# A change to a kernel

A Trainium2 kernel in raw Bass. Each change is traced through the code before it is run; then its result is given, and at the end why.

## The inputs

The reference program's inputs, by name, type and shape:

~~~text
x: float32 [6250, 64]
src: int32 [200000]
dst: int32 [200000]
edge_attr_64: float32 [200000, 64]
edge_weight: float32 [200000]
L0_gnn_weights: float32 [5]
L0_gnn_Wgcn: float32 [64, 64]
L0_gnn_bgcn: float32 [64]
L0_gnn_Wsage_s: float32 [64, 64]
L0_gnn_Wsage_n: float32 [64, 64]
L0_gnn_bsage: float32 [64]
L0_gnn_gin_eps: float32 []
L0_gnn_Wgin: float32 [64, 64]
L0_gnn_bgin: float32 [64]
L0_gnn_Wgc1: float32 [64, 64]
L0_gnn_Wgc2: float32 [64, 64]
L0_gnn_bgc: float32 [64]
L0_gnn_Wedge: float32 [64, 64]
L0_gnn_bedge: float32 [64]
~~~

## The kernel

This version passes the check below. Parts that the changes do not touch are left out, as marked.

~~~python
from contextlib import ExitStack
import concourse.bass as bass
import numpy as np
from concourse import mybir
F32 = mybir.dt.float32
BF16 = mybir.dt.bfloat16
I32 = mybir.dt.int32
U32 = mybir.dt.uint32
ALU = mybir.AluOpType
ACT = mybir.ActivationFunctionType
AX = mybir.AxisListType
P = 128
N, D = 6250, 64
E = 200000
TILES = 8
CHUNK = P * TILES
CHUNKS = -(-E // CHUNK)
LAST_START = E - CHUNK
LAST_OLD = (CHUNKS - 1) * CHUNK - LAST_START
UNROLL = 4
STEPS = CHUNKS // UNROLL
EARLY = 20
LATE = CHUNKS - EARLY
LATE_STEPS = LATE // UNROLL
WINDOW = 48
WINDOWS = -(-N // WINDOW)
NT = -(-N // P)
NPAD = P * NT
# ... lines 29 to 40 stand in the diff
    with ctx:
        def sb(name, shape, dt=F32):
            return ctx.enter_context(nc.sbuf_tensor(name, shape, dt))
        def pb(name, shape):
            return ctx.enter_context(nc.psum_tensor(name, shape, F32))
        def sem(name):
            return ctx.enter_context(nc.semaphore(name))
        table = nc.dram_tensor("node_table", [NPAD, TROW], F32, kind="Internal").ap()
        LOW, HIGH = P, CHUNKS - P
        groups = ((0, P), (1, HIGH))
        sums = sb("sums", [P, 2, SUMS])
# ... lines 52 to 55 left out
        row_w = area[:, 4 * CHUNK:6 * CHUNK].rearrange("p (g e) -> p g e", g=2)
        attr = sb("attr", [P, UNROLL, TILES, D])
        FEATS, HOTS = UNROLL * TILES * BLOCK, UNROLL * TILES * 3 * WINDOW
        ring = sb("ring", [P, FEATS + HOTS])
        feat = ring[:, 0:FEATS].rearrange("p (u j b) -> p u j b", u=UNROLL, b=BLOCK)
# ... lines 61 to 66 stand in the diff
        unfit = sb("unfit", [P, 2])
        unfit_any = sb("unfit_any", [P, 1])
        fits = sb("fits", [P, 1])
        base = sb("base", [P, 2])
        base_row = sb("base_row", [1, CHUNKS], I32)
        passes = sb("passes", [1, 1], I32)
        e_src = sb("e_src", [P, CHUNKS + UNROLL, TILES], U32)
        e_dst = sb("e_dst", [P, CHUNKS, TILES])
        e_win = sb("e_win", [P, CHUNKS, TILES], BF16)
# ... lines 76 to 101 stand in the diff
        inv_count = sb("inv_count", [P, NT])
        table_sb = sb("table_sb", [P, NT, TROW])
        idx = sb("idx", [P, UNROLL, TILES], U32)
        wroot = sb("wroot", [P, UNROLL, TILES])
# ... lines 106 to 109 left out
        sizes = (2 * TILES * D, TILES * D, TILES * 3 * WINDOW, CHUNK, TILES * NT)
        ends = np.cumsum(sizes).tolist()
        early = sb("early", [P, ends[-1]])
        feat_e, attr_e, hot_e, high_e, low_e = (early[:, b - n:b] for b, n in zip(ends, sizes))
# ... lines 114 to 120 stand in the diff
        eps_sb = sb("eps_sb", [P, 1])
        eps_ln = sb("eps_ln", [P, 1])
        gin_scale = sb("gin_scale", [P, 1])
        W_node = sb("W_node", [D + 1, D])
        W_sum = sb("W_sum", [P, D])
        W_pair = sb("W_pair", [P, 2, D])
        h_node = parts_h[:, :].rearrange("p (t d) -> p t d", d=D)
        h = ring[:, 0:NT * D].rearrange("p (t d) -> p t d", d=D)
        h_tmp = ring[:, NT * D:(NT + 4 * GROUP) * D].rearrange("p (k t d) -> p k t d", k=4, d=D)
        squares = attr_flat[:, 0:2 * GROUP * D].rearrange("p (s t d) -> p s t d", s=2, d=D)
        mean = sb("mean", [P, NT])
# ... lines 132 to 146 stand in the diff
        dve_chain, pass_step = sem("dve_chain"), sem("pass_step")
        pool_chain = sem("pool_chain")
        unfit_ready, unfit_counted = sem("unfit_ready"), sem("unfit_counted")
# ... lines 150 to 162 stand in the diff
        attr_loaded = [sem(f"attr_loaded{u}") for u in range(UNROLL)]
        hot_made, wroot_ready, hots_ready = sem("hot_made"), sem("wroot_ready"), sem("hots_ready")
        summed_in = sem("summed_in")
        relu_ready = sem("relu_ready")
        chunk_product = sem("chunk_product")
        early_idx_loaded, early_gathered = sem("early_idx_loaded"), sem("early_gathered")
        src_all_loaded, attr_e_loaded = sem("src_all_loaded"), sem("attr_e_loaded")
        distance_ready, high_ready = sem("distance_ready"), sem("high_ready")
        roots_product, early_chain, early_copied = sem("roots_product"), sem("early_chain"), sem("early_copied")
        early_summed, early_hots_ready = sem("early_summed"), sem("early_hots_ready")
        early_relu_ready, early_product, early_added = sem("early_relu_ready"), sem("early_product"), sem("early_added")
        added = sem("added")
        weights_mixed = sem("weights_mixed")
        out_product, out_taken = sem("out_product"), sem("out_taken")
        centred, squared, var_ready, root_ready = sem("centred"), sem("squared"), sem("var_ready"), sem("root_ready")
        out_ready, stored = sem("out_ready"), sem("stored")
# ... lines 179 to 187 stand in the diff
            return flip_ps[(q - 1) % 2].rearrange("p (j c) -> p j c", j=4)[:, :, 0:n]
        def first_windows(eng, c, n):
            return nc.values_load_multi_w_load_instructions(
                base_row[0:1, bass.ds(c, n)], engines=(eng.engine,), min_val=0, max_val=N - 1,
                skip_runtime_bounds_check_because="destinations are nodes")[1]
        def window_at(first, v):
            return nc.s_assert_within(first + v * WINDOW, 0, NPAD,
                                      skip_runtime_bounds_check_because="first is 0 in all passes but the first")
# ... lines 196 to 205 left out
        ROWS_LOADED = 4 * 16
        def node_rows(t, rows):
# ... lines 208 to 210 left out
            rest = N - full * NT
            return ((v[0:cut], rows[0:cut]), (v[cut:full], rows[cut:full]),
                    (t[full * NT:N, :].rearrange("(p t) d -> p t d", p=1), rows[full:full + 1, 0:rest]))
        X_LOADED = 3 * 16
        @block.sync
        def _(sp):
            sp.dma_start(early_idx.bitcast(I32), src[0:EARLY * CHUNK].rearrange(
                "(c p j) -> p c j", p=P, j=TILES)).then_inc(early_idx_loaded, 16)
            load_rows(sp, dst, raw_dst, dst_loaded)
            load_rows(sp, src, raw_src, src_loaded)
# ... lines 221 to 232 stand in the diff
            sp.wait_ge(base_stored, 1)
            n_pass = sp.value_load(passes[0:1, 0:1], min_val=1, max_val=WINDOWS)
            with sp.Fori(0, n_pass) as v:
                def load_attributes(i, u):
                    start = (i * UNROLL + u + EARLY) * CHUNK
                    if u == UNROLL - 1:
                        start = nc.s_assert_within(
                            start - (i // (LATE_STEPS - 1)) * ((CHUNKS - 1) * CHUNK - LAST_START), min_val=0,
                            max_val=LAST_START, skip_runtime_bounds_check_because="the last chunk is moved back")
                    sp.wait_ge(relu_ready, v * LATE + i * UNROLL + u + 1)
                    sp.dma_start(attr[:, u, :, :].rearrange("p j d -> p (j d)"),
                                 edge_attr[bass.ds(start, CHUNK), :].rearrange(
                                     "(p j) d -> p (j d)", p=P)).then_inc(attr_loaded[u], 16)
                with sp.Fori(0, EARLY) as i:
# ... lines 247 to 253 stand in the diff
                            sp.wait_ge(early_relu_ready, v * EARLY + i + 1)
                            sp.dma_start(attr_e.rearrange("p j d -> p (j d)"),
                                         edge_attr[bass.ds(i * CHUNK, CHUNK), :].rearrange(
                                             "(p j) d -> p (j d)", p=P)).then_inc(attr_e_loaded, 16)
# ... lines 258 to 260 left out
            full, rest = N // NT, N % NT
# ... lines 262 to 275 left out
        def _(pool):
            nc.gpsimd.memset(ident[:], 0.0).then_inc(pool_chain, 1)
            nc.gpsimd.memset(row_far[:], 0.0).then_inc(pool_chain, 1)
            nc.gpsimd.memset(ones[:], 1.0).then_inc(consts, 1)
            pool.wait_ge(pool_chain, 2)
            nc.gpsimd.affine_select(out=ident[:], in_=ident[:], compare_op=ALU.not_equal, fill=1.0, base=0,
                                    pattern=[[-1, P]], channel_multiplier=1).then_inc(consts, 1)
            nc.gpsimd.affine_select(out=row_far[:, 0:LAST_OLD], in_=row_far[:, 0:LAST_OLD], compare_op=ALU.not_equal,
                                    fill=FAR, base=-(HIGH - 1), pattern=[[0, LAST_OLD]],
# ... lines 285 to 292 stand in the diff
                    nc.gpsimd.indirect_dma_start(
                        out=early_x[:, c, j], out_offset=None, in_=x,
                        in_offset=bass.IndirectOffsetOnAxis(ap=early_idx[:, c, j:j + 1], axis=0),
                    ).then_inc(early_gathered, 16)
                if c == 0:
                    nc.gpsimd.iota(root_part[:, NT:NT + 1], [[0, 1]], base=0, channel_multiplier=1,
                                   allow_small_or_imprecise_dtypes=True).then_inc(consts, 1)
                    nc.gpsimd.iota(minus_mid[:], [[0, 1]], base=-(NT // 2), channel_multiplier=-NT,
                                   allow_small_or_imprecise_dtypes=True).then_inc(consts, 1)
                    nc.gpsimd.memset(table_sb[:, :, D:TROW], 0.0).then_inc(pad_x, 1)
# ... lines 303 to 306 left out
            n_pass = pool.value_load(passes[0:1, 0:1], min_val=1, max_val=WINDOWS)
# ... lines 308 to 320 left out
        def _(act):
            load_rows(act, edge_weight, row_w, w_loaded)
            for k, W in enumerate((Wgcn, Wsage_s, Wsage_n, Wgin, Wgc1, Wgc2, Wedge)):
                for half in range(2):
                    act.dma_start(W_in[half * D:(half + 1) * D, k, :], W).then_inc(small_loaded, 16)
            for k, b in enumerate((bgcn, bsage, bgin, bgc, bedge)):
# ... lines 327 to 332 stand in the diff
                    act.wait_ge(src_loaded, ROWS_LOADED)
                    for g, n in groups:
                        nc.scalar.copy(row_src[0:n, g], raw_src[0:n, g]).then_inc(rows_ready, 1)
                for g, n in groups:
                    for half in range(TILES // 4):
# ... lines 338 to 391 stand in the diff
                            act.wait_ge(early_summed, v * EARLY + i + 1)
                            nc.scalar.activation(feat_e[:, :, 0:D], attr_e, ACT.Relu).then_inc(early_relu_ready, 1)
                with act.Fori(0, EARLY) as i:
                    act.wait_ge(src_all_loaded, (v * EARLY + i + 1) * 16)
                    nc.scalar.activation(high_e, src_all, ACT.Square, bias=minus_mid[:]).then_inc(distance_ready, 1)
                    act.wait_ge(early_product, v * EARLY + i + 1)
                    nc.scalar.copy(feat_e[:, :, D:2 * D], early_x[:, i]).then_inc(early_copied, 1)
# ... lines 399 to 404 stand in the diff
                    nc.scalar.activation(squares[:, g % 2], h[:, g * GROUP:(g + 1) * GROUP], ACT.Square).then_inc(squared, 1)
                if g > 0:
                    tiles = slice((g - 1) * GROUP, g * GROUP)
                    act.wait_ge(var_ready, g)
                    nc.scalar.activation(deg_root[:, tiles], var[:, tiles], ACT.Sqrt, bias=eps_ln[:], scale=1.0 / D
                                         ).then_inc(root_ready, 1)
        @block.vector
        def _(dve):
            chain = [0]
            def link(ins):
# ... lines 415 to 427 stand in the diff
            for g, n in groups:
                nc.vector.tensor_reduce(out=least[0:n, g:g + 1], in_=raw_dst[0:n, g], axis=AX.X, op=ALU.min)
                last = nc.vector.tensor_reduce(out=most[0:n, g:g + 1], in_=raw_dst[0:n, g], axis=AX.X, op=ALU.max)
            link(last)
            link(nc.vector.tensor_tensor(out=unfit[:], in0=most[:], in1=least[:], op=ALU.subtract))
            link(nc.vector.tensor_scalar(unfit[:], unfit[:], WINDOW - 0.5, None, ALU.is_gt))
            nc.vector.tensor_reduce(out=unfit_any[:], in_=unfit[:], axis=AX.X, op=ALU.max).then_inc(unfit_ready, 1)
# ... lines 435 to 440 left out
            nc.vector.scalar_tensor_tensor(out=row_dst[0:HIGH, 1], in0=raw_dst[0:HIGH, 1], scalar=base[0:HIGH, 1:2],
                                           in1=row_far[0:HIGH], op0=ALU.subtract, op1=ALU.add).then_inc(base_ready, 1)
            dve.wait_ge(base_flipped, 1)
            nc.vector.tensor_copy(base_row[:], misc_ps[0:1, P:P + CHUNKS]).then_inc(base_stored, 1)
            q = 0
            for g, n in groups:
                for half in range(TILES // 4):
                    q += 1
# ... lines 449 to 502 stand in the diff
            lo, hi = slice(0, D), slice(D, P)
            def scaled(to, of, by):
                return nc.vector.tensor_scalar(to, of, by, None, ALU.mult)
            def plus(to, of, by):
# ... lines 507 to 516 left out
            link(plus(W_node[D:D + 1], b_in[D:D + 1, 1], mix_sb[D:D + 1, 1:2]))
            plus(W_node[lo], W_in[lo, GC1], mix_sb[lo, 3:4])
            link(plus(W_node[D:D + 1], b_in[D:D + 1, 2], mix_sb[D:D + 1, 2:3]))
            nc.vector.tensor_tensor(out=W_node[lo], in0=W_node[lo], in1=ident[lo, 0:D], op=ALU.add)
# ... lines 521 to 536 stand in the diff
            nc.vector.tensor_copy(table_sb[:, :, D:D + 1], inv_root[:, :].unsqueeze(2)).then_inc(table_ready, 1)
            dve.wait_ge(sums_zeroed, 2)
# ... lines 539 to 545 stand in the diff
                        c = i * UNROLL + u + EARLY
                        it = v * LATE + i * UNROLL + u
                        turn = v * LATE_STEPS + i + 1
# ... lines 549 to 552 left out
                        dve.wait_ge(gathered[u], turn * (16 * TILES))
                        nc.vector.tensor_tensor(out=wroot[:, u], in0=e_w[:, c], in1=feat[:, u, :, 2 * D],
                                                op=ALU.mult).then_inc(wroot_ready, 1)
# ... lines 556 to 560 left out
                    def add(u):
# ... lines 562 to 577 left out
                    if early:
                        first, = first_windows(dve, i, 1)
# ... lines 580 to 582 left out
                def add_sums(acc, first, done):
                    to = bass.ds(window_at(first, v), WINDOW)
# ... lines 585 to 599 left out
                    def then(ins):
                        steps[0] += 1
                        ins.then_inc(early_chain, 1)
                        dve.wait_ge(early_chain, count + steps[0])
# ... lines 604 to 627 left out
            def combine(g):
                tiles, s = slice(g * GROUP, (g + 1) * GROUP), g % 2
# ... lines 630 to 642 left out
            def scale(g):
                tiles = slice(g * GROUP, (g + 1) * GROUP)
# ... lines 645 to 647 left out
            for g in range(GROUPS + 1):
                if g < GROUPS:
                    combine(g)
                if g > 0:
                    tiles = slice((g - 1) * GROUP, g * GROUP)
                    dve.wait_ge(squared, g)
                    nc.vector.tensor_reduce(out=var[:, tiles], in_=squares[:, (g - 1) % 2], axis=AX.X, op=ALU.add).then_inc(var_ready, 1)
                if g > 1:
                    scale(g - 2)
            scale(GROUPS - 1)
        @block.tensor
        def _(pe):
# ... lines 660 to 666 stand in the diff
            for g, n in groups:
                last = nc.tensor.transpose(misc_ps[0:1, P + g * P:P + g * P + n], base[0:n, g:g + 1], ident[0:n, 0:n])
            last.then_inc(base_flipped, 1)
            q = 0
            for k, rows in enumerate((row_dst, row_w, row_src)):
                if k == 1:
                    pe.wait_ge(w_loaded, ROWS_LOADED)
                for g, n in groups:
# ... lines 675 to 677 left out
                    for half in range(TILES // 4):
# ... lines 679 to 681 left out
                        elif q > DST_FLIPS + 2:
                            pe.wait_ge(flip_used, q - 2 - DST_FLIPS)
                        for j in range(4):
                            last = nc.tensor.transpose(flip_ps[(q - 1) % 2][:, j * P:j * P + n],
                                                       v[0:n, 4 * half + j], ident[0:n, 0:n])
# ... lines 687 to 729 stand in the diff
                        last = nc.tensor.matmul(to[:, 0:3 * WINDOW], features[:, j, 0:2 * D],
                                                hots[:, j].rearrange("p k n -> p (k n)"),
# ... lines 732 to 737 stand in the diff
                            last = nc.tensor.matmul(root_ps[:, j * (NT + 1):(j + 1) * (NT + 1)],
                                                    high_e[:, j:CHUNK:TILES], root_part[:, :], start=True, stop=True)
                        last.then_inc(roots_product, 1)
                    for u in range(UNROLL):
# ... lines 742 to 745 left out
                        segment_sums(acc_ps[u % 2], feat[:, u], hot[:, u]).then_inc(chunk_product, 1)
                        if early and u == 1:
                            pe.wait_ge(early_relu_ready, v * EARLY + i + 2)
                            pe.wait_ge(early_hots_ready, v * EARLY + i + 1)
                            pe.wait_ge(early_added, (v * EARLY + i + 1) * 3)
                            segment_sums(acc_e, feat_e, hot_e).then_inc(early_product, 1)
                with pe.Fori(0, EARLY) as i:
                    late_step(i, True)
                with pe.Fori(EARLY, LATE_STEPS) as i:
# ... lines 755 to 761 stand in the diff
                for k, to, W in ((0, sum_ps[g % 2], W_sum[:, :]), (1, pair_ps[g % 2], W_pair[:, :, :].rearrange("p a d -> p (a d)"))):
                    for n in range(GROUP):
                        t = g * GROUP + n
                        last = nc.tensor.matmul(to[:, n], sums[:, k, t:t + (P - 1) * NT + 1:NT], W, start=True, stop=True)
                last.then_inc(out_product, 1)
# ... lines 767 to 783 left out
~~~

## The check

Each version is built for the chip and then run in the instruction-level simulator with its race detector on. The run must end, and the outputs must be finite and agree with the reference within bounds. A version can fail by a data race, a semaphore race, a deadlock, NaN or inf, wrong values, a read of memory that it has not written, or a refusal by the build. The simulator fills memory that was never written with NaN and refuses most reads of bytes that still belong to an earlier tile.

## Change 1, to the kernel above

~~~diff
--- before.py
+++ after.py
@@ -29,12 +29,13 @@
 SUMS = NPAD + WINDOW
 TROW = D + 4
 BLOCK = D + TROW
-DEG_CHUNKS = 2
-DEG_SLOTS = 4
+BITS = WINDOW.bit_length()
+SHIFTED = NT + NT
+PAD = 1 << (BITS - 1)
 FAR = 1.0e6
 EPS = 1e-5
 GROUP = 7
-assert CHUNKS == STEPS * UNROLL and EARLY % UNROLL == 0 and EARLY <= LATE_STEPS and NT >= WINDOW and NT % GROUP == 0 and UNROLL == 2 * DEG_CHUNKS
+assert CHUNKS == STEPS * UNROLL and EARLY % UNROLL == 0 and EARLY <= LATE_STEPS and NT >= WINDOW and NT % GROUP == 0 and 2 * PAD > WINDOW
 def build(nc, x, src, dst, edge_attr, edge_weight, mix, Wgcn, bgcn, Wsage_s, Wsage_n, bsage,
           gin_eps, Wgin, bgin, Wgc1, Wgc2, bgc, Wedge, bedge, out):
     ctx = ExitStack()
@@ -61,6 +62,8 @@
         hot = ring[:, FEATS:FEATS + HOTS].rearrange("p (u j k n) -> p u j k n", u=UNROLL, k=3, n=WINDOW)
         attr_flat = attr[:, :, :, :].rearrange("p u j b -> p (u j b)")
         row_far = ring[:, SUMS + 12 * D:SUMS + 12 * D + CHUNK]
+        kept = ring[:, 0:CHUNK]
+        signs = ring[:, CHUNK:2 * CHUNK]
         row_dst = attr_flat[:, 0:2 * CHUNK].rearrange("p (g e) -> p g e", g=2)
         least = sb("least", [P, 2])
         most = sb("most", [P, 2])
@@ -76,26 +79,32 @@
         scratch = sb("scratch", [P, CHUNKS * TILES])
         e_tmp = scratch[:, :].rearrange("p (c j) -> p c j", j=TILES)
         e_w = sb("e_w", [P, CHUNKS, TILES])
-        assert NT * D * 2 == CHUNKS * TILES * 4
         parts_h = sb("parts_h", [P, NT * D])
-        w_parts = parts_h[:, :].bitcast(BF16).rearrange("p (c j k) -> p c j k", j=TILES, k=4)
         ident = sb("ident", [P, P])
         ones = sb("ones", [P, P])
         iota_b = sb("iota_b", [P, NT], BF16)
         minus_mid = sb("minus_mid", [P, 1])
         at = SUMS + 12 * D + CHUNK
-        iota_t = ring[:, at:at + WINDOW * DEG_CHUNKS * TILES // 2].bitcast(BF16).rearrange("p (n j) -> p n j", n=WINDOW)
-        at += WINDOW * DEG_CHUNKS * TILES // 2
         assert FEATS <= SUMS and at + EARLY * TILES <= FEATS + HOTS
         early_idx = ring[:, at:at + EARLY * TILES].bitcast(U32).rearrange("p (c j) -> p c j", j=TILES)
         win_off = sb("win_off", [P, 1])
         zero = sb("zero", [P, 1])
-        w_stage = sb("w_stage", [P, DEG_SLOTS, DEG_CHUNKS, TILES, 4], BF16)
-        hot_b = scratch[:, :].bitcast(BF16)[:, 0:DEG_SLOTS * WINDOW * DEG_CHUNKS * TILES].rearrange(
-            "p (s n j) -> p s n j", s=DEG_SLOTS, n=WINDOW)
-        deg_sum = ring[:, 0:SUMS]
-        deg_node = scratch[:, 0:2 * 4 * NT].rearrange("p (k t) -> p k t", t=NT)
-        deg_max = sb("deg_max", [P, NT, 2])
+        at = 2 * CHUNK
+        def piece(n):
+            nonlocal at
+            at += n
+            return ring[:, at - n:at]
+        slots, cuts, row_starts = piece(WINDOW), piece(WINDOW + 1), piece(P + 2)
+        at_least = piece(2 * (P + 2)).rearrange("p (g n) -> p g n", g=2)
+        row_hot = piece(2 * (P + 2)).rearrange("p (g n) -> p g n", g=2)
+        signed = piece(2 * (WINDOW + 1)).rearrange("p (g n) -> p g n", g=2)
+        at_node, row_no, rest, bit, bit_off = piece(2), piece(2), piece(2), piece(2 * BITS), piece(2 * BITS)
+        bit, bit_off = (t.rearrange("p (k g) -> p k g", g=2) for t in (bit, bit_off))
+        window_deg = piece(2 * 2 * 2 * (PAD + SHIFTED)).rearrange("p (s g k n) -> p s g k n", s=2, g=2, k=2)
+        unmoved = piece(2 * 2 * SHIFTED).rearrange("p (g k n) -> p g k n", g=2, k=2)
+        assert at <= SUMS
+        deg_node = scratch[:, 0:2 * NT].rearrange("p (k t) -> p k t", t=NT)
+        deg_max = sb("deg_max", [P, 2, NT])
         deg_root = sb("deg_root", [P, NT])
         root_part = sb("root_part", [P, NT + 1])
         inv_root = root_part[:, 0:NT]
@@ -114,7 +123,8 @@
         feat_e, attr_e, low_e = (t.rearrange("p (j n) -> p j n", j=TILES) for t in (feat_e, attr_e, low_e))
         hot_e = hot_e.rearrange("p (j k n) -> p j k n", j=TILES, k=3)
         src_all = high_e.bitcast(I32)
-        xT = early[0:D + 1, 0:2 * GROUP * P].rearrange("p (s c) -> p s c", s=2)
+        xT = sb("xT", [D + 1, P])
+        x_tile = sb("x_tile", [P, D])
         W_in = ring[:, SUMS:SUMS + 7 * D].rearrange("p (k d) -> p k d", d=D)
         b_in = ring[0:D + 1, SUMS + 7 * D:SUMS + 12 * D].rearrange("p (k d) -> p k d", d=D)
         mix_sb = sb("mix_sb", [P, 5])
@@ -132,15 +142,16 @@
         var = sb("var", [P, NT])
         psum = pb("psum", [P, 8 * 512])
         bank = [psum[:, k * 512:(k + 1) * 512] for k in range(8)]
-        acc_ps, flip_ps, misc_ps, node_ps, deg_ps = bank[0:2], bank[2:4], bank[4], bank[5:7], bank[0:2] + bank[5:7]
+        acc_ps, flip_ps, misc_ps, x_ps, node_ps = bank[0:2], bank[2:4], bank[4], bank[2][0:D, 0:P], bank[3][:, 0:D]
         acc_e, root_ps = bank[7], bank[4]
-        x_ps = [psum[0:D, s * 1024:s * 1024 + GROUP * P] for s in range(2)]
+        w_ps = psum[:, 0:1024], psum[:, 5 * 512:7 * 512]
+        deg_ps = bank[7][:, 0:2 * NT].rearrange("p (k t) -> p k t", t=NT)
         sum_ps = [psum[:, s * 2048:s * 2048 + GROUP * D].rearrange("p (t c) -> p t c", c=D) for s in range(2)]
         pair_ps = [psum[:, s * 2048 + 512:s * 2048 + 512 + GROUP * 2 * D].rearrange("p (t c) -> p t c", c=2 * D)
                    for s in range(2)]
         dst_loaded, src_loaded, w_loaded = sem("dst_loaded"), sem("src_loaded"), sem("w_loaded")
         far_ready, pad_x, pair_zeroed, sums_zeroed = sem("far_ready"), sem("pad_x"), sem("pair_zeroed"), sem("sums_zeroed")
-        ones_part, deg_zeroed, zero_ready = sem("ones_part"), sem("deg_zeroed"), sem("zero_ready")
+        zero_ready = sem("zero_ready")
         x_loaded, small_loaded = sem("x_loaded"), sem("small_loaded")
         consts = sem("consts")
         gathers_begun, windows_set = sem("gathers_begun"), sem("windows_set")
@@ -150,13 +161,13 @@
         base_ready, base_flipped, base_stored = sem("base_ready"), sem("base_flipped"), sem("base_stored")
         rows_ready, flipped, flip_used = sem("rows_ready"), sem("flipped"), sem("flip_used")
         dst_flip_used = sem("dst_flip_used")
-        w_high, w_split = sem("w_high"), sem("w_split")
-        w_staged, src_wrapped = sem("w_staged"), sem("src_wrapped")
-        deg_summed, deg_turned = sem("deg_summed"), sem("deg_turned")
-        hot_b_ready, deg_product, deg_added = sem("hot_b_ready"), sem("deg_product"), sem("deg_added")
+        src_wrapped, w_lifted = sem("src_wrapped"), sem("w_lifted")
+        cuts_set, signs_summed = sem("cuts_set"), sem("signs_summed")
+        deg_chain, windows_moved = sem("deg_chain"), sem("windows_moved")
+        deg_product, deg_added = sem("deg_product"), sem("deg_added")
         root_in, root_out = sem("root_in"), sem("root_out")
         table_ready, table_stored = sem("table_ready"), sem("table_stored")
-        x_flipped, x_flip_used, ones_row = sem("x_flipped"), sem("x_flip_used"), sem("ones_row")
+        tile_taken, x_flipped, x_flip_used, ones_row = sem("tile_taken"), sem("x_flipped"), sem("x_flip_used"), sem("ones_row")
         node_product, node_taken = sem("node_product"), sem("node_taken")
         staged = sem("staged")
         gathered = [sem(f"gathered{u}") for u in range(UNROLL)]
@@ -179,9 +190,10 @@
         FLIPS = 3 * 2 * (TILES // 4)
         DST_FLIPS = FLIPS // 3
         GROUPS = NT // GROUP
+        ALONE = NT - LATE_STEPS
+        def node_tile(i):
+            return ALONE + i
         block = ctx.enter_context(nc.Block())
-        flat_w, flat_tmp = e_w[:, :, :].rearrange("p c j -> p (c j)"), scratch[:, :]
-        parts = w_parts[:, :, :, :].rearrange("p c j k -> p (c j) k")
         def flip_place(t, g, n, half):
             return t[:, g * P:g * P + n, 4 * half:4 * half + 4].rearrange("p c j -> p j c")
         def flip_of(q, n):
@@ -221,12 +233,6 @@
             sp.wait_ge(pad_x, 2)
             for of, to in node_rows(x, table_sb[:, :, 0:D]):
                 sp.dma_start(to, of).then_inc(x_loaded, 16)
-            sp.wait_ge(deg_summed, 1)
-            for k in range(DEG_CHUNKS):
-                for part in range(4):
-                    row = 32 * k + part
-                    sp.dma_start(deg_node[:, 4 * k + part, :],
-                                 deg_sum[row:row + 1, 0:NPAD].rearrange("k (p t) -> k p t", t=NT)).then_inc(deg_turned, 16)
             sp.wait_ge(table_ready, 1)
             sp.dma_start(table.rearrange("(p t) d -> p (t d)", p=P),
                          table_sb[:, :, :].rearrange("p t d -> p (t d)")).then_inc(table_stored, 16)
@@ -247,7 +253,6 @@
                     for u in range(UNROLL):
                         load_attributes(i, u)
                         if u == 1:
-                            sp.wait_ge(node_taken, GROUPS)
                             sp.wait_ge(roots_product, v * EARLY + i + 1)
                             sp.dma_start(src_all, src[bass.ds(i * CHUNK, CHUNK)].rearrange("(a e) -> a e", a=1)
                                          .to_broadcast([P, CHUNK])).then_inc(src_all_loaded, 16)
@@ -285,8 +290,9 @@
                                     channel_multiplier=1).then_inc(far_ready, 1)
             nc.gpsimd.iota(iota_b[:], [[1, NT]], base=0, channel_multiplier=0,
                            allow_small_or_imprecise_dtypes=True).then_inc(consts, 1)
-            nc.gpsimd.iota(iota_t[:], [[1, WINDOW], [0, DEG_CHUNKS * TILES]], base=0, channel_multiplier=0,
-                           allow_small_or_imprecise_dtypes=True).then_inc(consts, 1)
+            for t, step, n in ((slots, 1, WINDOW), (cuts, 1, WINDOW + 1), (row_starts, NT, P + 2)):
+                nc.gpsimd.iota(t, [[step, n]], base=0, channel_multiplier=0,
+                               allow_small_or_imprecise_dtypes=True).then_inc(consts, 1)
             pool.wait_ge(early_idx_loaded, 16)
             for c in range(EARLY):
                 for j in range(TILES):
@@ -327,6 +333,9 @@
                 act.dma_start(b_in[D:D + 1, k, :], b.rearrange("(a d) -> a d", a=1)).then_inc(small_loaded, 16)
             act.dma_start(mix_sb[:, :], mix.rearrange("(a k) -> a k", a=1).to_broadcast([P, 5])).then_inc(small_loaded, 16)
             act.dma_start(eps_sb[:, :], gin_eps.to_broadcast([P, 1])).then_inc(small_loaded, 16)
+            act.wait_ge(w_loaded, ROWS_LOADED)
+            for g, n in groups:
+                nc.scalar.copy(w_ps[g][0:n], row_w[0:n, g]).then_inc(w_lifted, 1)
             q = DST_FLIPS
             for to in (e_w, e_src):
                 if to is e_src:
@@ -338,54 +347,51 @@
                         q += 1
                         act.wait_ge(flipped, q)
                         nc.scalar.copy(flip_place(to, g, n, half), flip_of(q, n)).then_inc(flip_used, 1)
-                if to is e_w:
-                    act.wait_ge(flip_used, q - DST_FLIPS)
-                    nc.scalar.copy(parts[:, :, 0], flat_w).then_inc(w_high, 1)
             act.wait_ge(flip_used, FLIPS - DST_FLIPS)
             nc.scalar.copy(idx[:, :, :], e_src[:, EARLY:EARLY + UNROLL]).then_inc(staged, UNROLL)
             nc.scalar.copy(e_src[:, CHUNKS:CHUNKS + UNROLL], e_src[:, EARLY:EARLY + UNROLL]).then_inc(src_wrapped, 1)
             act.wait_ge(src_wrapped, 1)
+            for t in range(ALONE):
+                act.wait_ge(x_flipped, t + 1)
+                if t == 0:
+                    act.wait_ge(ones_row, 1)
+                nc.scalar.copy(xT[0:D], x_ps).then_inc(x_flip_used, 1)
+                act.wait_ge(node_product, t + 1)
+                nc.scalar.copy(h_node[:, t], node_ps).then_inc(node_taken, 1)
             act.wait_ge(base_stored, 1)
             n_pass = act.value_load(passes[0:1, 0:1], min_val=1, max_val=WINDOWS)
-            act.wait_ge(w_split, 1)
-            act.wait_ge(ones_part, 1)
             with act.Fori(0, n_pass) as v:
-                act.wait_ge(deg_product, v * 2 * STEPS + DEG_SLOTS)
-                def stage_weights(i, half):
-                    for s in range(2):
-                        act.wait_ge(deg_product, v * 2 * STEPS + i * 2 + s + 1)
-                        nc.scalar.copy(w_stage[:, 2 * half + s],
-                                       w_parts[:, bass.ds(i * UNROLL + s * DEG_CHUNKS, DEG_CHUNKS)]).then_inc(w_staged, 1)
-                with act.Fori(0, STEPS // 2) as i2:
-                    stage_weights(i2 * 2, 0)
-                    stage_weights(i2 * 2 + 1, 1)
-                stage_weights(STEPS - 1, 0)
+                act.wait_ge(cuts_set, v + 1)
+                for n in range(WINDOW + 1):
+                    for g, rows in groups:
+                        last = nc.scalar.activation(signs[0:rows], row_dst[0:rows, g], ACT.Sign, bias=cuts[0:rows, n:n + 1],
+                                                    scale=-1.0, accum_out=signed[0:rows, g, n:n + 1])
+                last.then_inc(signs_summed, 1)
             act.wait_ge(zero_ready, 1)
-            for k in range(2):
-                nc.scalar.copy(sums[:, k], zero[:, 0:1].to_broadcast([P, SUMS])).then_inc(sums_zeroed, 1)
+            nc.scalar.copy(sums[:, 0], zero[:, 0:1].to_broadcast([P, SUMS])).then_inc(sums_zeroed, 1)
             act.wait_ge(root_in, 1)
-            nc.scalar.activation(deg_root[:], deg_max[:, :, 0], ACT.Sqrt).then_inc(root_out, 1)
-            for g in range(GROUPS + 1):
-                if g < GROUPS:
-                    act.wait_ge(x_flipped, g + 1)
-                    if g == 0:
-                        act.wait_ge(ones_row, 1)
-                    nc.scalar.copy(xT[0:D, g % 2], x_ps[g % 2]).then_inc(x_flip_used, 1)
-                if g > 0:
-                    act.wait_ge(node_product, g)
-                    nc.scalar.copy(h_node[:, (g - 1) * GROUP:g * GROUP],
-                                   node_ps[(g - 1) % 2][:, 0:GROUP * D].rearrange("p (t d) -> p t d", d=D)
-                                   ).then_inc(node_taken, 1)
+            nc.scalar.activation(deg_root[:], deg_max[:, 0], ACT.Sqrt).then_inc(root_out, 1)
             act.sem_inc(relu_ready, UNROLL)
             act.sem_inc(early_relu_ready, 1)
-            act.wait_ge(consts, 6)
-            act.wait_ge(node_taken, GROUPS)
+            act.wait_ge(consts, 8)
             act.wait_ge(early_gathered, EARLY * TILES * 16)
             with act.Fori(0, n_pass) as v:
                 def late_step(i, early):
                     for u in range(UNROLL):
                         act.wait_ge(gathered[u], (v * LATE_STEPS + i + 1) * (16 * TILES))
                         nc.scalar.copy(idx[:, u], e_src[:, (i + 1) * UNROLL + u + EARLY]).then_inc(staged, 1)
+                        if u == 0:
+                            step = v * LATE_STEPS + i + ALONE
+                            act.wait_ge(node_product, step)
+                            was = nc.s_assert_within(node_tile(i - 1) + (LATE_STEPS - 1 - i) // (LATE_STEPS - 1) * LATE_STEPS, ALONE,
+                                                     NT - 1, skip_runtime_bounds_check_because="the tile before, or the last one")
+                            nc.scalar.copy(h_node[:, bass.ds(was, 1)].rearrange("p t d -> p (t d)"), node_ps).then_inc(node_taken, 1)
+                            act.wait_ge(x_flipped, step + 1)
+                            nc.scalar.copy(xT[0:D], x_ps).then_inc(x_flip_used, 1)
+                            after = nc.s_assert_within(node_tile(i + 1) - i // (LATE_STEPS - 1) * LATE_STEPS, ALONE, NT - 1,
+                                                       skip_runtime_bounds_check_because="the next tile, or the first one")
+                            nc.scalar.copy(x_tile[:], table_sb[:, bass.ds(after, 1), 0:D].rearrange("p t d -> p (t d)")
+                                           ).then_inc(tile_taken, 1)
                         act.wait_ge(summed_in, v * LATE + i * UNROLL + u + 1)
                         nc.scalar.activation(feat[:, u, :, 0:D], attr[:, u], ACT.Relu).then_inc(relu_ready, 1)
                         if early and u == 1:
@@ -399,6 +405,8 @@
                     late_step(i, True)
                 with act.Fori(EARLY, LATE_STEPS) as i:
                     late_step(i, False)
+            act.wait_ge(node_product, n_pass * LATE_STEPS + ALONE)
+            nc.scalar.copy(h_node[:, NT - 1], node_ps).then_inc(node_taken, 1)
             for g in range(GROUPS + 1):
                 if g < GROUPS:
                     act.wait_ge(centred, g + 1)
@@ -415,13 +423,14 @@
                 chain[0] += 1
                 ins.then_inc(dve_chain, 1)
                 dve.wait_ge(dve_chain, chain[0])
-            dve.sem_inc(deg_added, DEG_SLOTS * DEG_CHUNKS)
             dve.sem_inc(added, 2 * 3)
             dve.sem_inc(early_added, 3)
             nc.vector.memset(zero[:], 0.0).then_inc(zero_ready, 1)
-            nc.vector.memset(w_parts[:, :, :, 3:4], 1.0).then_inc(ones_part, 1)
-            nc.vector.memset(deg_sum[:], 0.0).then_inc(deg_zeroed, 1)
+            nc.vector.memset(sums[:, 1], 0.0).then_inc(sums_zeroed, 1)
             nc.vector.memset(eps_ln[:], EPS)
+            nc.vector.memset(xT[D:D + 1], 1.0).then_inc(ones_row, 1)
+            nc.vector.memset(deg_node, 0.0)
+            nc.vector.memset(row_hot, 0.0)
             nc.vector.memset(least[:], 0.0)
             link(nc.vector.memset(most[:], 0.0))
             dve.wait_ge(dst_loaded, ROWS_LOADED)
@@ -449,54 +458,6 @@
                     dve.wait_ge(flipped, q)
                     nc.vector.tensor_copy(flip_place(e_dst, g, n, half), flip_of(q, n)).then_inc(dst_flip_used, 1)
             dve.wait_ge(dst_flip_used, DST_FLIPS)
-            dve.wait_ge(w_high, 1)
-            link(nc.vector.tensor_tensor(out=flat_tmp, in0=flat_w, in1=parts[:, :, 0], op=ALU.subtract))
-            link(nc.vector.tensor_copy(parts[:, :, 1], flat_tmp))
-            nc.vector.tensor_tensor(out=parts[:, :, 2], in0=flat_tmp, in1=parts[:, :, 1], op=ALU.subtract).then_inc(w_split, 1)
-            dve.wait_ge(w_split, 1)
-            n_pass = dve.value_load(passes[0:1, 0:1], min_val=1, max_val=WINDOWS)
-            def window(v, count):
-                nc.vector.tensor_scalar(e_tmp[:], e_dst[:], win_off[:, 0:1], -1.0, ALU.subtract, ALU.max).then_inc(pass_step, 1)
-                dve.wait_ge(pass_step, count + v * 3 + 1)
-                nc.vector.tensor_scalar(e_win[:], e_tmp[:], float(WINDOW), None, ALU.min).then_inc(pass_step, 1)
-                nc.vector.tensor_scalar(win_off[:], win_off[:], float(WINDOW), None, ALU.add).then_inc(pass_step, 1)
-                dve.wait_ge(pass_step, count + v * 3 + 3)
-                dve.sem_inc(windows_set, 1)
-            dve.wait_ge(consts, 4)
-            link(nc.vector.memset(win_off[:], 0.0))
-            dve.wait_ge(deg_zeroed, 1)
-            with dve.Fori(0, n_pass) as v:
-                window(v, 0)
-                def one_hots(i, half):
-                    before = dve.snap(v * 2 * STEPS + i * 2)
-                    for s in range(2):
-                        slot = 2 * half + s
-                        dve.wait_ge(deg_product, before + (s + 1))
-                        tiles = e_win[:, bass.ds(i * UNROLL + s * DEG_CHUNKS, DEG_CHUNKS)].rearrange("p c j -> p (c j)")
-                        nc.vector.tensor_tensor(
-                            out=hot_b[:, slot], in0=tiles.unsqueeze(1).to_broadcast([P, WINDOW, DEG_CHUNKS * TILES]),
-                            in1=iota_t[:, :, :], op=ALU.is_equal).then_inc(hot_b_ready, 1)
-                def add_degrees(i, half):
-                    firsts = first_windows(dve, i * UNROLL, UNROLL)
-                    for s in range(2):
-                        slot = 2 * half + s
-                        dve.wait_ge(deg_product, v * 2 * STEPS + i * 2 + (s + 1 + DEG_SLOTS))
-                        dve.wait_ge(deg_added, v * CHUNKS + i * UNROLL + (s + DEG_SLOTS) * DEG_CHUNKS)
-                        for k in range(DEG_CHUNKS):
-                            u = s * DEG_CHUNKS + k
-                            to = deg_sum[32 * k:32 * k + 4, bass.ds(window_at(firsts[u], v), WINDOW)]
-                            nc.vector.tensor_tensor(out=to, in0=to, in1=deg_ps[slot][32 * k:32 * k + 4, 0:WINDOW],
-                                                    op=ALU.add).then_inc(deg_added, 1)
-                one_hots(0, 0)
-                with dve.Fori(0, STEPS // 2) as i2:
-                    one_hots(i2 * 2 + 1, 1)
-                    add_degrees(i2 * 2, 0)
-                    one_hots(i2 * 2 + 2, 0)
-                    add_degrees(i2 * 2 + 1, 1)
-                add_degrees(STEPS - 1, 0)
-            dve.wait_ge(deg_added, n_pass * CHUNKS + DEG_SLOTS * DEG_CHUNKS)
-            dve.sem_inc(deg_summed, 1)
-            nc.vector.memset(xT[D:D + 1], 1.0).then_inc(ones_row, 1)
             dve.wait_ge(small_loaded, 16 * 21)
             dve.wait_ge(pair_zeroed, 1)
             GCN, SAGE_S, SAGE_N, GIN, GC1, GC2, EDGE = range(7)
@@ -521,16 +482,71 @@
             link(plus(W_node[D:D + 1], b_in[D:D + 1, 3], mix_sb[D:D + 1, 3:4]))
             link(plus(W_node[D:D + 1], b_in[D:D + 1, 4], mix_sb[D:D + 1, 4:5]))
             dve.sem_inc(weights_mixed, 1)
-            dve.wait_ge(deg_turned, 16 * 8)
-            high, mid, low, count = (deg_node[:, k::4, :] for k in range(4))
-            for to, of in ((high, mid), (high, low)):
-                link(nc.vector.tensor_tensor(out=to, in0=to, in1=of, op=ALU.add))
-            for k, of in enumerate((deg_node[:, 0::4], deg_node[:, 3::4])):
-                last = nc.vector.tensor_tensor(out=deg_max[:, :, k], in0=of[:, 0], in1=of[:, 1], op=ALU.add)
-            link(last)
-            nc.vector.tensor_scalar(deg_max[:], deg_max[:], 1.0, None, ALU.max).then_inc(root_in, 1)
+            n_pass = dve.value_load(passes[0:1, 0:1], min_val=1, max_val=WINDOWS)
+            def window(v, count):
+                nc.vector.tensor_scalar(e_tmp[:], e_dst[:], win_off[:, 0:1], -1.0, ALU.subtract, ALU.max).then_inc(pass_step, 1)
+                dve.wait_ge(pass_step, count + v * 3 + 1)
+                nc.vector.tensor_scalar(e_win[:], e_tmp[:], float(WINDOW), None, ALU.min).then_inc(pass_step, 1)
+                nc.vector.tensor_scalar(win_off[:], win_off[:], float(WINDOW), None, ALU.add).then_inc(pass_step, 1)
+                dve.wait_ge(pass_step, count + v * 3 + 3)
+                dve.sem_inc(windows_set, 1)
+            dve.wait_ge(consts, 6)
+            nc.vector.tensor_copy(at_node, base[:])
+            link(nc.vector.tensor_scalar(cuts, cuts, -0.5, None, ALU.add))
+            dve.wait_ge(w_lifted, 2)
+            DEG_LINKS = 6 + 4 * BITS
+            with dve.Fori(0, n_pass) as v:
+                before = dve.snap(v * DEG_LINKS)
+                links = [0]
+                def then(ins):
+                    links[0] += 1
+                    ins.then_inc(deg_chain, 1)
+                    dve.wait_ge(deg_chain, before + links[0])
+                dve.sem_inc(cuts_set, 1)
+                nc.vector.memset(window_deg, 0.0)
+                for g in range(2):
+                    last = nc.vector.tensor_scalar(at_least[:, g], row_starts, at_node[:, g:g + 1], None, ALU.is_le)
+                then(last)
+                nc.vector.tensor_tensor(out=row_hot[:, :, 1:], in0=at_least[:, :, 0:P + 1], in1=at_least[:, :, 1:], op=ALU.subtract)
+                then(nc.vector.tensor_reduce(out=row_no, in_=at_least, axis=AX.X, op=ALU.add))
+                then(nc.vector.tensor_scalar(row_no, row_no, -float(NT), float(NT), ALU.mult, ALU.add))
+                then(nc.vector.tensor_tensor(out=rest, in0=row_no, in1=at_node, op=ALU.add))
+                for k in reversed(range(BITS)):
+                    then(nc.vector.tensor_scalar(bit[:, k], rest, float(1 << k), None, ALU.is_ge))
+                    then(nc.vector.scalar_tensor_tensor(out=rest, in0=bit[:, k], scalar=-float(1 << k), in1=rest,
+                                                        op0=ALU.mult, op1=ALU.add))
+                then(nc.vector.tensor_scalar(bit_off, bit, -1.0, 1.0, ALU.mult, ALU.add))
+                for n in range(WINDOW):
+                    for g, rows in groups:
+                        last = nc.vector.scalar_tensor_tensor(
+                            out=kept[0:rows], in0=row_dst[0:rows, g], scalar=slots[0:rows, n:n + 1], in1=w_ps[g][0:rows],
+                            op0=ALU.is_equal, op1=ALU.mult, accum_out=window_deg[0:rows, 0, g, 0, PAD + n:PAD + n + 1])
+                dve.wait_ge(signs_summed, v + 1)
+                for g, rows in groups:
+                    last = nc.vector.tensor_tensor(out=window_deg[0:rows, 0, g, 1, PAD:PAD + WINDOW], in0=signed[0:rows, g, 1:],
+                                                   in1=signed[0:rows, g, 0:WINDOW], op=ALU.subtract)
+                then(last)
+                for turn, k in enumerate(reversed(range(BITS))):
+                    of, to = window_deg[:, turn % 2], window_deg[:, 1 - turn % 2]
+                    for g, rows in groups:
+                        last = nc.vector.tensor_scalar(unmoved[0:rows, g], of[0:rows, g, :, PAD:], bit_off[0:rows, k, g:g + 1], None, ALU.mult)
+                    then(last)
+                    for g, rows in groups:
+                        last = nc.vector.scalar_tensor_tensor(
+                            out=to[0:rows, g, :, PAD:], in0=of[0:rows, g, :, PAD - (1 << k):PAD - (1 << k) + SHIFTED],
+                            scalar=bit[0:rows, k, g:g + 1], in1=unmoved[0:rows, g], op0=ALU.mult, op1=ALU.add)
+                    if k:
+                        then(last)
+                last.then_inc(windows_moved, 1)
+                dve.wait_ge(deg_product, v + 1)
+                for t in (at_node, slots, cuts):
+                    nc.vector.tensor_scalar(t, t, float(WINDOW), None, ALU.add)
+                then(nc.vector.tensor_tensor(out=deg_node, in0=deg_node, in1=deg_ps, op=ALU.add))
+                assert links[0] == DEG_LINKS and BITS % 2 == 0
+            nc.vector.tensor_scalar(deg_max[:, 0], deg_node[:, 0], 1.0, None, ALU.max)
+            nc.vector.tensor_scalar(deg_max[:, 1], deg_node[:, 1], 0.5, 1.0, ALU.mult, ALU.max).then_inc(root_in, 1)
             dve.wait_ge(root_in, 1)
-            link(nc.vector.reciprocal(inv_count[:], deg_max[:, :, 1]))
+            link(nc.vector.reciprocal(inv_count[:], deg_max[:, 1]))
             dve.wait_ge(root_out, 1)
             link(nc.vector.reciprocal(inv_root[:], deg_root[:]))
             dve.wait_ge(x_loaded, X_LOADED)
@@ -539,7 +555,7 @@
             dve.wait_ge(early_gathered, EARLY * TILES * 16)
             link(nc.vector.memset(win_off[:], 0.0))
             with dve.Fori(0, n_pass) as v:
-                window(v, n_pass * 3)
+                window(v, 0)
                 def late_step(i, early):
                     firsts = first_windows(dve, EARLY + i * UNROLL, UNROLL)
                     def features(u):
@@ -660,7 +676,7 @@
             pe.sem_inc(chunk_product, UNROLL)
             pe.sem_inc(roots_product, 1)
             pe.sem_inc(early_product, 1)
-            pe.wait_ge(consts, 4)
+            pe.wait_ge(consts, 6)
             pe.wait_ge(unfit_ready, 1)
             nc.tensor.matmul(misc_ps[:, 0:1], ones[:], unfit_any[:], start=True, stop=True).then_inc(unfit_counted, 1)
             pe.wait_ge(base_ready, 1)
@@ -687,43 +703,27 @@
                         last.then_inc(flipped, 1)
             pe.wait_ge(base_stored, 1)
             n_pass = pe.value_load(passes[0:1, 0:1], min_val=1, max_val=WINDOWS)
-            pe.sem_inc(deg_product, DEG_SLOTS)
+            pe.wait_ge(x_loaded, X_LOADED)
+            pe.wait_ge(weights_mixed, 1)
+            pe.wait_ge(flip_used, FLIPS - DST_FLIPS)
+            def flip_x(tile):
+                nc.tensor.transpose(x_ps, tile, ident[:]).then_inc(x_flipped, 1)
+            def node_part():
+                nc.tensor.matmul(node_ps, xT[:, :], W_node[:, :], start=True, stop=True).then_inc(node_product, 1)
+            for t in range(ALONE):
+                flip_x(table_sb[:, t, 0:D])
+                pe.wait_ge(x_flip_used, t + 1)
+                node_part()
+                pe.wait_ge(node_taken, t + 1)
+            flip_x(table_sb[:, ALONE, 0:D])
             with pe.Fori(0, n_pass) as v:
-                def sum_degrees(i, half):
-                    for s in range(2):
-                        slot, step = 2 * half + s, v * 2 * STEPS + i * 2 + s
-                        pe.wait_ge(hot_b_ready, step + 1)
-                        pe.wait_ge(w_staged, step + 1)
-                        pe.wait_ge(deg_added, (step + 1) * DEG_CHUNKS)
-                        for k in range(DEG_CHUNKS):
-                            for j in range(TILES):
-                                last = nc.tensor.matmul(deg_ps[slot][32 * k:32 * k + 4, 0:WINDOW], w_stage[:, slot, k, j],
-                                                        hot_b[:, slot, :, k * TILES + j], start=(j == 0), stop=(j == TILES - 1))
-                        last.then_inc(deg_product, 1)
-                with pe.Fori(0, STEPS // 2) as i2:
-                    sum_degrees(i2 * 2, 0)
-                    sum_degrees(i2 * 2 + 1, 1)
-                sum_degrees(STEPS - 1, 0)
-            pe.wait_ge(deg_summed, 1)
-            pe.wait_ge(x_loaded, X_LOADED)
-            pe.wait_ge(flip_used, FLIPS - DST_FLIPS)
-            for g in range(GROUPS + 1):
-                if g < GROUPS:
-                    if g >= 2:
-                        pe.wait_ge(x_flip_used, g - 1)
-                    for n in range(GROUP):
-                        last = nc.tensor.transpose(x_ps[g % 2][:, n * P:(n + 1) * P], table_sb[:, g * GROUP + n, 0:D], ident[:])
-                    last.then_inc(x_flipped, 1)
-                if g == 1:
-                    pe.wait_ge(weights_mixed, 1)
-                if g > 0:
-                    pe.wait_ge(x_flip_used, g)
-                    if g > 2:
-                        pe.wait_ge(node_taken, g - 2)
-                    for n in range(GROUP):
-                        last = nc.tensor.matmul(node_ps[(g - 1) % 2][:, n * D:(n + 1) * D],
-                                                xT[:, (g - 1) % 2, n * P:(n + 1) * P], W_node[:, :], start=True, stop=True)
-                    last.then_inc(node_product, 1)
+                pe.wait_ge(windows_moved, v + 1)
+                for g, rows in groups:
+                    for part in range(2):
+                        last = nc.tensor.matmul(deg_ps, row_hot[0:rows, g, 1 - part:1 - part + P],
+                                                window_deg[0:rows, 0, g, :, PAD + part * NT:PAD + (part + 1) * NT],
+                                                start=(g, part) == (0, 0), stop=(g, part) == (1, 1))
+                last.then_inc(deg_product, 1)
             with pe.Fori(0, n_pass) as v:
                 def segment_sums(to, features, hots):
                     for j in range(TILES):
@@ -732,6 +732,12 @@
                                                 start=(j == 0), stop=(j == TILES - 1))
                     return last
                 def late_step(i, early):
+                    step = v * LATE_STEPS + i + ALONE
+                    pe.wait_ge(x_flip_used, step + 1)
+                    pe.wait_ge(node_taken, step + 1)
+                    pe.wait_ge(tile_taken, v * LATE_STEPS + i + 1)
+                    node_part()
+                    flip_x(x_tile[:])
                     if early:
                         pe.wait_ge(high_ready, v * EARLY + i + 1)
                         for j in range(TILES):
@@ -755,7 +761,7 @@
                     late_step(i, False)
             pe.wait_ge(early_added, (n_pass * EARLY + 1) * 3)
             pe.wait_ge(added, (n_pass * LATE + 2) * 3)
-            pe.wait_ge(node_taken, GROUPS)
+            pe.wait_ge(node_taken, n_pass * LATE_STEPS + ALONE + 1)
             for g in range(GROUPS):
                 if g >= 2:
                     pe.wait_ge(out_taken, g - 1)
~~~

### Trace

1. Hunks in diff order:
 - Constants: `DEG_*` become `BITS`, `SHIFTED`, `PAD`.
 - `kept`, `signs` and the `piece` buffers go into `ring`. `w_parts`, `w_stage`, `hot_b`, `iota_t`, `deg_sum` go; `deg_node` becomes 2*NT of `scratch`.
 - `xT` leaves `early`; `x_tile` is new.
 - PSUM: `x_ps` bank 2, `node_ps` bank 3, `w_ps` banks 0-1 and 5-6, `deg_ps` bank 7.
 - Semaphores are exchanged.
 - SP: the turning DMAs and a `node_taken` wait go.
 - Pool: one iota becomes three.
 - ACT: weight lift, sign sums, five node tiles alone, the rest inside `late_step`.
 - DVE: early memsets, weights before degrees, new degree loop.
 - PE: one degree matmul group, node tiles in `late_step`.

2. Sizes. N=6250 gives NT=49 and NPAD=6272; CHUNKS=196, LATE=176, LATE_STEPS=44, ALONE=5, BITS=6, PAD=32, SHIFTED=98, SUMS=6320. Pieces start at 2048: 48+49+130 gives 2275, `at_least` 2535, `row_hot` 2795, `signed` 2893, the five small ones 2923, `window_deg` 1040 to 3963, `unmoved` 392 to 4355. That is under 6320, so W_in (6320 up), `row_far` and `early_idx` are clear. `BITS % 2 == 0` and `2 * PAD > WINDOW` hold. SBUF changes by +512 +256 −512 bytes per partition; the total cannot be formed, since lines 52-55 and 106-109 are left out.

3. `consts`: Pool increments for ones, ident, iota_b and three iotas make 6; root_part and minus_mid make 8. PE and DVE wait 6, ACT 8. Does the weight mix read `ident` before `dve.wait_ge(consts, 6)`, which now comes later? DVE has already passed `dve.wait_ge(base_flipped, 1)`, which PE raises after its own wait on 6. Ordered.

4. `n_pass` on DVE is now loaded without the removed `w_split` wait. `passes` is written in left-out DVE lines; later `link` calls wait on completions of later DVE instructions, and VectorE is a strict FIFO by the Trainium skill's engine-queue text. Closed. The full `base[:]` is copied to `at_node`; whether partitions 68-127 of column 1 are written is in left-out lines, though `least` is memset over all partitions.

5. Degree arithmetic. `at_least[r]` is 1 when 49r ≤ base, so `row_hot[1+r]` is 1 only for the base's row, and `row_hot[0]` keeps the memset zero. `row_no` becomes −49·row and `rest` lies in 0..48, six bits. Slot n=47 shifted by 48 lands at 95, inside 98. With k=5 the source slice starts at PAD−32=0, in zeroed padding. Turns 0..5 alternate halves 0→1 ... 1→0, so PE's read of half 0 is the final one. Part 0 uses `row_hot[1:129]` with columns 0..48; part 1 uses `row_hot[0:128]`, meaning row+1, with columns 49..97. Both write all of `deg_ps`, start on the first and stop on the fourth.

6. Counts. `signed[n]` sums sign(cut−dst), with cuts at n−0.5, so neighbours differ by twice the count; `deg_max[:, 1]` multiplies by 0.5. Moved-back edges carry FAR and match no slot. Does `signed` need a clear? The Trainium skill describes the accumulator output as the sum along the free dimension, and the 98 columns that are read are all written over their rows.

7. `deg_chain`: 4 links, 12 for bits, 1 `bit_off`, 1 counts, 6+5 in the shifts, 1 `deg_node` = 30 = 6+24. The k=0 result goes to `windows_moved` instead, and `dve.wait_ge(deg_product, v + 1)` covers it. `cuts` changes only after `signs_summed`, and `cuts_set` follows the final link.

8. Same-engine overwrites: `kept` and `signs` are rewritten with no wait between, but nothing reads them, and DVE and ACT are strict FIFO. `window_deg` is memset before the links that precede its accumulator writes.

9. PSUM. ACT fills `w_ps` in banks 0-1, 5-6; DVE reads after `dve.wait_ge(w_lifted, 2)`, one PSUM input per instruction, as the Trainium skill's PSUM page requires. PE then works in banks 2, 3, 4 and 7. `acc_ps` in banks 0-1 needs features made after the table, hence after the degree loop. `acc_e` shares bank 7 with `deg_ps`, but its matmul needs relu increments that ACT gives after `root_in`. Before `flip_x` reuses bank 2, PE waits `flip_used` 8; the DVE flips precede those through PE's ring waits, part of which is left out.

10. `deg_node` aliases `e_tmp`. The only remaining `window` call is in the late loop, after `deg_max` has been computed and linked. `row_dst` aliases `attr`; attribute DMAs wait for `relu_ready`, raised after ACT's wait on `root_in`. Gathers into `feat` over the pieces need the stored table. No early overwrite.

11. `sums[:, 1]` is now zeroed at the start while `sums[:, 0]` stays late. Does `area` or `row_src` lie in half 1? `area` needs at least 6144 of 6320 columns, so it would fit half 0; lines 52-55 are left out, so this stays open and carries no verdict.

12. Node tiles, alone: PE's flip t makes `x_flipped` t+1; ACT copies `xT`, PE's product makes t+1, ACT takes it, PE waits `node_taken` t+1. After t=4, tile 5 is flipped (6). `ones_row` precedes the first copy, and the W_node products follow `weights_mixed`.
 Late i=0: ACT waits product 5, already there; `was`=4+44=48, so tile 4's product temporarily goes to slot 48. `node_taken`=6, `xT` gets tile 5, `x_tile` gets tile 6. PE waits 6, 6, 1, makes product 6 and flip 7.
 i=1: ACT waits product 6 and writes slot 5; `x_flipped`≥7 guards `x_tile`. i=20: slot 24, next tile 26. i=43: slot 47, `after`=49−44=5. For one pass the products end at 49, ACT's final copy puts tile 48 into slot 48, and `node_taken`=50 matches PE's last wait. On a second pass, i=0 writes the true tile 48.

13. Deadlock? PE's step i now waits for ACT's u=0 part, which needs `gathered[0]` of step i and ACT's step i−1. Those rest on PE's step i−1, as far as printed, and ACT raises all three semaphores before it waits for `summed_in`. The leading increments of `early_product` and `roots_product` remain. No cycle shows. The removed SP and ACT `node_taken` waits protected `xT` inside `early`; `xT` now has its own bytes.

14. PE and ACT read `table_sb[..., 0:D]` while DVE writes column D: disjoint bytes. ACT is ordered after the x loads through `x_flipped`, since PE waits `x_loaded`.

15. Weighing: no fault is established. The riskiest new access is the shared `x_ps`/`xT`/`x_tile`/`node_ps` rotation in the late loop, closed by `act.wait_ge(node_product, step)` and `act.wait_ge(x_flipped, step + 1)` together with PE's three waits. Residual doubt is hidden aliasing of `sums`, the SBUF total and builder handling of the index expressions. The forecast is that it passes.

Verdict before the run: it passes the check (chance of passing: 77 in 100).

### Result

The version failed with a data race.

~~~text
RaceCondition: Single-core race (core 0)
WRITE(ring) without proper synchronization with prior op WRITE(ring) which is DVE instruction #63, but this WRITE is only synchronized with DVE instructions through #62.
Prior Instruction I-1555 : DVE TensorScalarPtr wait:S[deg_chain]>=R[DVE_tmp_1552] out=[dt.float32@ring_set:[[8832, 128], [1, 1024]], dt.float32@ring_set+2955:[[8832, 128], [1, 1]]] in=[dt.float32@attr_set:[[2048, 128], [1, 1024]], dt.float32@ring_set+2048:[[8832, 128], [1, 1]], dt.float32@psum_set:[[4096, 128], [1, 1024]]] op0=AluOpType.is_equal reverse0=False op1=AluOpType.mult reverse1=False apply_transpose=False is_tensor_scalar_addr=False is_scalar_tensor_tensor=True is_tensor_tensor_scan=False negate_second_output=False 
Current Instruction I-1556 : DVE TensorScalarPtr out=[dt.float32@ring_set:[[8832, 68], [1, 1024]], dt.float32@ring_set+3215:[[8832, 68], [1, 1]]] in=[dt.float32@attr_set+1024:[[2048, 68], [1, 1024]], dt.float32@ring_set+2048:[[8832, 68], [1, 1]], dt.float32@psum_set+2560:[[4096, 68], [1, 1024]]] op0=AluOpType.is_equal reverse0=False op1=AluOpType.mult reverse1=False apply_transpose=False is_tensor_scalar_addr=False is_scalar_tensor_tensor=True is_tensor_tensor_scan=False negate_second_output=False 
~~~

## Trying a fix

The message sets two DVE writes of `ring` columns 0 to 1023 against each other: I-1555, DVE instruction #63, over 128 partitions, and I-1556 over 68. Both are the slot loop's `scalar_tensor_tensor`, whose full output is `out=kept[0:rows]`, for g=0 and g=1. I-1555 raises no semaphore, so I-1556 is synchronized only through #62. Step 8 dismissed this because nothing reads `kept`, but to the race detector VectorE's queue order does not order two VectorE writes to the same bytes. The ACT loop makes the same slip with `signs`. A repair must wait for each write before the next. Separate buffers cannot serve 96 and 98 writes without reuse, so each DVE write joins `deg_chain`, giving 30+96=126 links, and each ACT write raises `signs_summed`, 98 per pass.

~~~diff
--- before.py
+++ after.py
@@ -363,9 +363,10 @@
             with act.Fori(0, n_pass) as v:
                 act.wait_ge(cuts_set, v + 1)
+                summed = act.snap(v * (2 * (WINDOW + 1)))
                 for n in range(WINDOW + 1):
                     for g, rows in groups:
-                        last = nc.scalar.activation(signs[0:rows], row_dst[0:rows, g], ACT.Sign, bias=cuts[0:rows, n:n + 1],
-                                                    scale=-1.0, accum_out=signed[0:rows, g, n:n + 1])
-                last.then_inc(signs_summed, 1)
+                        nc.scalar.activation(signs[0:rows], row_dst[0:rows, g], ACT.Sign, bias=cuts[0:rows, n:n + 1],
+                                             scale=-1.0, accum_out=signed[0:rows, g, n:n + 1]).then_inc(signs_summed, 1)
+                        act.wait_ge(signs_summed, summed + (2 * n + g + 1))
             act.wait_ge(zero_ready, 1)
             nc.scalar.copy(sums[:, 0], zero[:, 0:1].to_broadcast([P, SUMS])).then_inc(sums_zeroed, 1)
@@ -495,5 +496,5 @@
             link(nc.vector.tensor_scalar(cuts, cuts, -0.5, None, ALU.add))
             dve.wait_ge(w_lifted, 2)
-            DEG_LINKS = 6 + 4 * BITS
+            DEG_LINKS = 6 + 4 * BITS + 2 * WINDOW
             with dve.Fori(0, n_pass) as v:
                 before = dve.snap(v * DEG_LINKS)
@@ -519,8 +520,8 @@
                 for n in range(WINDOW):
                     for g, rows in groups:
-                        last = nc.vector.scalar_tensor_tensor(
+                        then(nc.vector.scalar_tensor_tensor(
                             out=kept[0:rows], in0=row_dst[0:rows, g], scalar=slots[0:rows, n:n + 1], in1=w_ps[g][0:rows],
-                            op0=ALU.is_equal, op1=ALU.mult, accum_out=window_deg[0:rows, 0, g, 0, PAD + n:PAD + n + 1])
-                dve.wait_ge(signs_summed, v + 1)
+                            op0=ALU.is_equal, op1=ALU.mult, accum_out=window_deg[0:rows, 0, g, 0, PAD + n:PAD + n + 1]))
+                dve.wait_ge(signs_summed, (v + 1) * (2 * (WINDOW + 1)))
                 for g, rows in groups:
                     last = nc.vector.tensor_tensor(out=window_deg[0:rows, 0, g, 1, PAD:PAD + WINDOW], in0=signed[0:rows, g, 1:],
~~~

Every write of `kept` and `signs` now completes before the next begins. `DEG_LINKS` matches its assertion at 126, and DVE waits for all 98 ACT increments of its pass; the next pass's increments follow `cuts_set`, hence that wait. No memory or semaphore is added. The remaining risk is a fault after instruction #63 that the race hid, in the shifts, the degree product or the late node tiles, whose recounted orders appear closed. Chance of passing: 76 in 100.

The patched version passed the check.

The pass bears out the cause for `kept`; no run tested the `signs` waits alone, and the patched version was not run on a chip. The patch cures the race by real completion waits. "A repair must wait for each write before the next" is too strong: with rotating slots, a write need only wait for the last writer of its own slot.

## Why change 1 failed

The rule comes from the message: a VectorE write that overlaps an earlier VectorE write needs a synchronisation covering that write, and the shared queue does not count as one. The old loop kept it: `one_hots` waited on `deg_product` before reusing a slot of `hot_b`.

Only the checker objects, as far as the printed code shows: nothing printed reads `kept` as this loop's result, so the order of these dump writes cannot alter a value, and the accumulator columns are disjoint.

The trace in hindsight. Step 8 stood at the exact lines and closed them with "nothing reads them, and DVE and ACT are strict FIFO". The first half argues harmlessness of values, while the check fails on an unordered pair of overlapping writes, read or not. The second took FIFO order for completion, while the message counts the later write as synchronised only through instruction #62.

Listing the output ranges of g=0 and g=1 would have shown the overlap on partitions 0-67 of `kept`, with no `then` inside the loop. The same listing exposes `signs`.

Step 4 leaned on FIFO too, but also on the waits of later `link` calls. The sizes of step 2, the 30 links of step 7 and the node-tile trips of step 12 hold for the version traced. Step 15's forecast fell with step 8.

To carry over. When successive VectorE or ScalarE instructions write one scratch buffer, such as the dump of an elementwise result beside an accumulator output, check that these writes are ordered by a completed wait or an explicit drain, or go to different slots, each reused only after such a wait or drain; being unread and on one queue does not satisfy this race detector.
